# A change to a kernel

A Trainium2 kernel in raw Bass. Each change is traced through the code before it is run; then its result is given, and at the end why.

## The inputs

From the reference program:

~~~python
kernel_name = 'mk_cond_seq_d2_seqx_r8_a44a9b'
~~~

The reference program's inputs, by name, type and shape:

~~~text
x: float32 [16, 128, 128]
cond_1024: float32 [16, 128]
mask_BxS_bk1: bool [16, 128]
L0_cond_norm1_w: float32 [128]
L0_cond_film1_w: float32 [128, 256]
L0_cond_film1_b: float32 [256]
L0_cond_q_w: float32 [128, 128]
L0_cond_q_b: float32 [128]
L0_cond_k_w: float32 [128, 128]
L0_cond_k_b: float32 [128]
L0_cond_v_w: float32 [128, 128]
L0_cond_v_b: float32 [128]
L0_cond_proj_w: float32 [128, 128]
L0_cond_proj_b: float32 [128]
L0_cond_norm2_w: float32 [128]
L0_cond_film2_w: float32 [128, 256]
L0_cond_film2_b: float32 [256]
L0_cond_mlp_w1: float32 [128, 512]
L0_cond_mlp_b1: float32 [512]
L0_cond_mlp_w2: float32 [512, 128]
L0_cond_mlp_b2: float32 [128]
L1_cond_qkv_w: float32 [384, 128]
L1_cond_qkv_b: float32 [384]
L1_cond_proj_w: float32 [128, 128]
L1_cond_proj_b: float32 [128]
L1_cond_fc1_w: float32 [512, 128]
L1_cond_fc1_b: float32 [512]
L1_cond_fc2_w: float32 [128, 512]
L1_cond_fc2_b: float32 [128]
L1_cond_ada_w: float32 [768, 128]
L1_cond_ada_b: float32 [768]
~~~

## The kernel

This version passes the check below. Parts that the changes do not touch are left out, as marked.

~~~python
from contextlib import ExitStack
import concourse.bass as bass
from concourse import mybir
F32 = mybir.dt.float32
F32R = mybir.dt.float32r
BF16 = mybir.dt.bfloat16
I32 = mybir.dt.int32
ALU = mybir.AluOpType
ACT = mybir.ActivationFunctionType
AX = mybir.AxisListType
B, N, C = 16, 128, 128
H, HD = 16, 8
F = 4 * C
FC = F // C
G = 4
EPS = 1e-6
MASKED = -1e9
MASK_ROW, MAX_ROW = 1, 2
TILE = 32
LEAD = 7
_W = [("cond", B), ("film1", 2 * C), ("film2", 2 * C), ("cols0", 16), ("q", C), ("k", C), ("vt", C),
      ("proj", C), ("x_end", 0), ("mlp1", F), ("mlp2", F), ("m_end", 0), ("ada", 6 * C),
      ("cols1", 16), ("q1", C), ("k1", C), ("v1", C), ("proj1", C), ("fc1", F), ("fc2", F)]
W_AT, _n = {}, 0
for _name, _size in _W:
    W_AT[_name] = _n
    _n += _size
W_ALL = _n
_R = [("proj_b", C), ("mlp_b2", C), ("proj1_b", C), ("fc2_b", C), ("gate_b", 2 * C)]
# ... lines 30 to 33 left out
R_ALL = _n
def build(nc, x, weights, rows, mask, gates, out):
    with ExitStack() as ctx:
        def sb(name, shape, dt=F32):
            return ctx.enter_context(nc.sbuf_tensor(name, shape, dt))
        def sem(name):
            return ctx.enter_context(nc.semaphore(name))
        W = sb("W", [128, W_ALL])
        R = sb("R", [128, R_ALL])
        xs = sb("xs", [N, B, C])
        xb = sb("xb", [N, B, C])
        agg = sb("agg", [N, G, 2])
        mean = sb("mean", [N, 2, B])
# ... lines 47 to 60 left out
        pT0 = [sb(f"apT{u}", [N, G, N]) for u in range(2)]
        amax = sb("amax", [N, 2, G])
        aden = sb("aden", [N, 2, G])
        arden = sb("arden", [N, 2, G])
        wvp = sb("wvp", [C, C])
        bias_a = sb("bias_a", [N, C])
        bcol = sb("bcol", [C, N])
        hid = [sb(f"hid{u}", [128, FC, G, N]) for u in range(2)]
        gmul = [sb(f"gmul{u}", [N, G, C]) for u in range(2)]
        cond_e = sb("cond_e", [C, B])
        cond_s = sb("cond_s", [C, B])
        cond_r = sb("cond_r", [C, B])
        silu = sb("silu", [C, B])
        gate_rows = sb("gate_rows", [B, 2, C])
        gate = sb("gate", [N, B, 2, C])
        pbias1 = sb("pbias1", [N, C])
        bcol1 = sb("bcol1", [C, N])
        gtmp = sb("gtmp", [N, G, C])
        dtmp = gtmp[:, 2:4]
        mask_i = gate[:, 0:B // 2].rearrange("n b g c -> n (b g c)").bitcast(I32)
        mask_b = sb("mask_b", [128, B, N], BF16)
        mask_ri = sb("mask_ri", [B, N], I32)
        aug = sb("aug", [B, 3, N])
        aug_rows = nc.dram_tensor("aug_rows", (3, B, N), F32, kind="Internal").ap()
        spare = sb("spare", [N, 1])
        xc = [sb(f"xc{u}", [N, C]) for u in range(4)]
        hc = [sb(f"hc{u}", [C, G, N]) for u in range(2)]
        q_sb, k_sb = pT0
        q_pad = sb("q_pad", [128, 4, B, N])
        k_pad = sb("k_pad", [128, 4, B, N])
        vx = [sb(f"vx{u}", [N, G, 8 * 64]) for u in range(2)]
        nm = [sb(f"nm{u}", [N, 16]) for u in range(2)]
        nmT = [sb(f"nmT{u}", [16, N]) for u in range(2)]
        pT = [shared[:, 4 * u:4 * u + 4] for u in range(2)]
        oT = [sb(f"oT{u}", [128, 2, N]) for u in range(2)]
        rden = [sb(f"rden{u}", [N, 16]) for u in range(2)]
        on = [sb(f"on{u}", [N, 16, HD]) for u in range(2)]
        onT = [sb(f"onT{u}", [C, N]) for u in range(2)]
        attn = [sb(f"attn{u}", [N, C]) for u in range(2)]
        gated = [sb(f"gated{u}", [N, C]) for u in range(2)]
        ps = ctx.enter_context(nc.psum_tensor("ps", [128, 8, 512], F32))
        def bank(i):
            return ps[:, i, :].rearrange("p (g n) -> p g n", g=G)
        def w(name, size=C, at=0):
            a = W_AT[name] + at
            return W[:, a:a + size]
        def row(name, size=C, at=0):
            a = R_AT[name] + at
            return R[:, a:a + size]
        def col(name, j):
            return w(name, 1, j)
        COL = {"q_b": 0, "k_b": 1, "v_b": 2, "n1": 3, "n2": 4, "film1": 5, "film2": 7, "mlp_b1": 9}
        COL1 = {"ada": 0, "v_b": 6, "fc1": 7, "q_b": 11, "k_b": 12}
        names = """x_in0 x_in1 x_in2 x_in3 w_film w_attn0 w_ada w_mlp0 w_block1 rows_in mask_in mask_rin gate_out gate_in y_out
            ident_ok half_ok spare_ok stats_ok film_mm a_hd pb_mm gate_mm film_one film_ok silu_e silu_one silu_ok
            ada_mm ada_ok gate_ok  wvp_mm wvp_ok bias_ok bcol_ok pbias_ok pad_zero aug_ok aug_out aug_in maskb_ok c_vinit
            a_pow a_xn a_xn0 a_xb a_T a_h a_Q a_K a_V a_qT a_kT a_v a_S a_max a_exp a_PT a_pT a_PV a_rden a_res
            b_pow b_xn b_xb b_T b_h b_M1 b_gelu b_M2 b_res
            c_pow c_xb c_gp c_xc c_Tx c_h c_Q c_K c_V c_q c_k c_v c_qs c_ks
            c_S c_max c_NT c_nm c_nms0 c_nms1 c_T c_exp c_PV c_oT c_T2 c_rden c_on c_T3 c_onT c_pr c_at c_ga c_res c_st
            d_pow d_xn d_xb d_T d_h d_M1 d_gelu d_raw d_g0 d_M2 d_gm d_gp d_res""".split()
        s = {n: sem(n) for n in names}
        PER_GROUP = 2 * G + 2
        def stats_end(k, g):
            return PER_GROUP * (G * k + g + 1)
        UP = (2, 0, 1, 3)
        RAW = 3
        K_BANK = (7, 6, 6, 6)
        V_BANK = (4, 6, 6, 6)
        NT_BANK = {1: 6}
        block = ctx.enter_context(nc.Block())
        @block.sync
        def _(sp):
            sp.dma_start(xs[:, 0:G], x[:, 0:G]).then_inc(s["x_in0"], 16)
            for n, (a, b) in enumerate((("q", "x_end"), ("ada", "q1"), ("mlp1", "m_end"), ("q1", None))):
                a, b = W_AT[a], W_AT[b] if b else W_ALL
                sp.dma_start(W[:, a:b], weights[:, a:b]).then_inc(s[("w_attn0", "w_ada", "w_mlp0", "w_block1")[n]], 16)
                if n == 0:
                    for g in range(1, 4):
                        sp.dma_start(xs[:, G * g:G * g + G], x[:, G * g:G * g + G]).then_inc(s[f"x_in{g}"], 16)
            sp.wait_ge(s["pad_zero"], 4)
            sp.wait_ge(s["aug_ok"], 3)
            sp.dma_start(aug_rows.rearrange("k b n -> b k n"), aug[:]).then_inc(s["aug_out"], 16)
            sp.wait_ge(s["aug_out"], 16)
            for k, (to, at) in enumerate(((q_pad, MASK_ROW), (k_pad, MASK_ROW), (k_pad, MAX_ROW))):
                sp.dma_start(to[at:128:TILE].rearrange("r t b n -> r t (b n)"),
                             aug_rows[k].rearrange("b n -> (b n)").partition_broadcast(4).unsqueeze(1)
                             .broadcast_to((4, 4, B * N))).then_inc(s["aug_in"], 16)
            sp.wait_ge(s["gate_ok"], 1)
            sp.dma_start(gates, gate_rows[:].rearrange("b g c -> b (g c)")).then_inc(s["gate_out"], 16)
            sp.wait_ge(s["gate_out"], 16)
            sp.wait_ge(s["maskb_ok"], 1)
            sp.dma_start(gate[:], gates.rearrange("b f -> (b f)").partition_broadcast(128)).then_inc(s["gate_in"], 16)
            def spread(to, of, g, signal):
                sp.dma_start(to[0:128:TILE // HD, :, G * g:G * g + G], of[:]).then_inc(s[signal], 16)
            def spread_q(g):
                sp.wait_ge(s["c_q"], g + 1)
                spread(q_pad, q_sb, g, "c_qs")
            def spread_k(g):
                sp.wait_ge(s["c_k"], g + 1)
                spread(k_pad, k_sb, g, "c_ks")
            def shift(b):
                sp.wait_ge(s["c_nm"], b + 1)
                sp.dma_start(q_pad[MAX_ROW:128:TILE, :, b], nmT[b % 2][:]).then_inc(s["c_nms" + "01"[b % 2]], 16)
            spread_q(0)
            spread_k(0)
            for b in range(B):
                shift(b)
                if b + G < B and b % G == 0:
                    spread_q(b // G + 1)
                if b == 2 or G < b < B - G and b % G == 1:
                    spread_k(b // G + 1)
            for n, (b, size) in enumerate(((0, G), (G, G), (2 * G, G), (3 * G, 2), (3 * G + 2, 1), (3 * G + 3, 1))):
                sp.wait_ge(s["d_res"], n + 1)
                sp.dma_start(out[:, b:b + size], xs[:, b:b + size]).then_inc(s["y_out"], 16)
            sp.wait_ge(s["y_out"], 6 * 16)
        @block.tensor
        def _(pe):
            mm = nc.tensor.matmul
            def transposes(dst, src, signal, far=None):
                for j in range(G):
                    if far is not None and j == G // 2:
                        dst = far
                    ins = nc.tensor.transpose(dst[:, j], src[:, j], ident[:])
                ins.then_inc(signal, 1)
            def a_norm(g):
                pe.wait_ge(s["a_xn"], g + 1)
                if g == 0:
                    pe.wait_ge(s["a_xn0"], 1)
                transposes(bank(0), xn[g % 2], s["a_T"], bank(4 + 3 * g) if g < 2 else None)
            def a_qk(g, n):
                if n == 0:
                    pe.wait_ge(s["a_h"], g + 1)
                    if g < 2:
                        pe.wait_ge(s["a_hd"], g + 1)
                mm(ps[:, 1 + n, :], w("qk"[n]), hT[g % 2][:], start=True, stop=True).then_inc(s[("a_Q", "a_K")[n]], 1)
            def a_value(g):
                pe.wait_ge(s["wvp_ok"], 1)
                for j in range(G):
                    ins = mm(bank(3)[:, j], hT[g % 2][:, j], wvp[:], start=True, stop=True, skip_group_check=True)
                ins.then_inc(s["a_V"], 1)
            def a_scores(g):
                u = g % 2
                pe.wait_ge(s["a_qT"], g + 1)
                pe.wait_ge(s["a_kT"], g + 1)
                for j in range(G):
                    ins = mm(bank(4 + 3 * u)[:, j], qT[u][:, j], kT[u][:, j], start=True, stop=True, skip_group_check=True)
                ins.then_inc(s["a_S"], 1)
                pe.wait_ge(s["a_v"], g + 1)
            def a_turn(g):
                pe.wait_ge(s["a_exp"], G * (g + 1))
                transposes(bank(5), p0[g % 2], s["a_PT"])
            def a_weighted(g):
                pe.wait_ge(s["a_pT"], g + 1)
                if g:
                    pe.wait_ge(s["a_res"], G * g)
                for j in range(G):
                    ins = mm(bank(6)[:, j], pT0[g % 2][:, j], v0[g % 2][:, j], start=True, stop=True, skip_group_check=True)
                ins.then_inc(s["a_PV"], 1)
            def m_norm(p, g, t_bank):
                pe.wait_ge(s[p + "xn"], g + 1)
                if g:
                    pe.wait_ge(s[p + "h"], g)
                transposes(bank(t_bank), xn[g % 2], s[p + "T"])
            def m_up(p, g, w1, h_bank, chunks=range(FC), some=slice(None)):
                for f in chunks[some]:
                    if f == chunks[0]:
                        pe.wait_ge(s[p + "h"], g + 1)
                    if p == "b_" and g:
                        pe.wait_ge(s["b_gelu"], FC * (g - 1) + chunks.index(f) + 1)
                    if p == "d_" and g == 1 and f == RAW:
                        pe.wait_ge(s["d_g0"], 1)
                    if p == "d_" and g > 1:
                        pe.wait_ge(s["d_gelu"], FC * (g - 2) + chunks.index(f) + 1)
                    mm(ps[:, h_bank + f, :], w(w1, C, C * f), hT[g % 2][:], start=True, stop=True).then_inc(s[p + "M1"], 1)
            def m_down(p, g, w2, o_bank, js=range(G)):
                if p == "d_":
                    pe.wait_ge(s["d_gelu"], FC * g) if g else pe.wait_ge(s["d_g0"], 2)
                else:
                    pe.wait_ge(s["b_gelu"], FC * (g + 1))
                if p == "b_" and 0 < g < 3:
                    pe.wait_ge(s["b_res"], g)
                if p == "d_" and g > 1:
                    pe.wait_ge(s["d_gm"], g - 1)
                for j in js:
                    for f in range(FC):
                        ins = mm(bank(o_bank)[:, j], hid[g % 2][:, f, j], w(w2, C, C * f),
                                 start=(f == 0), stop=(f == FC - 1), skip_group_check=True)
                    if j == G - 1 or (p == "d_" and (j == G // 2 - 1 or g == 3 and j == 2)):
                        ins.then_inc(s[p + "M2"], 1)
            def turn_x(b):
                pe.wait_ge(s["c_xc"], b + 1)
                nc.tensor.transpose(ps[:, 6, N * (b % G):N * (b % G) + N], xc[b % 4][:], ident[:]).then_inc(s["c_Tx"], 1)
            def project_q(g):
                pe.wait_ge(s["c_h"], G * (g + 1))
                mm(ps[:, 6, :], w("q1"), hc[g % 2][:], start=True, stop=True).then_inc(s["c_Q"], 1)
            def project_k(g):
                mm(ps[:, K_BANK[g], :], w("k1"), hc[g % 2][:], start=True, stop=True).then_inc(s["c_K"], 1)
            def project_v(g):
                for j in range(G):
                    ins = mm(bank(V_BANK[g])[:, j], hc[g % 2][:, j], w("v1"), start=True, stop=True,
                             skip_group_check=True)
                ins.then_inc(s["c_V"], 1)
            def scores(b):
                if b % G == 0:
                    pe.wait_ge(s["c_qs"], 16 * (b // G + 1))
                    pe.wait_ge(s["c_ks"], 16 * (b // G + 1))
                if b:
                    pe.wait_ge(s["c_max"], 2 * b)
                if b > 1:
                    pe.wait_ge(s["c_exp"], 2 * (b - 2) + 1)
                for t in range(4):
                    for r in range(4):
                        some = slice(TILE * r, TILE * r + TILE)
                        ins = mm(bank(r)[:, t], q_pad[some, t, b], k_pad[some, t, b], start=True, stop=True,
                                 skip_group_check=True)
                ins.then_inc(s["c_S"], 1)
            def scores_t(b):
# ... lines 279 to 288 left out
                for t in range(4):
                    for r in range(4):
                        some = slice(TILE * r, TILE * r + TILE)
                        ins = mm(bank((0, 1, 4, 5)[r])[:, t], k_pad[some, t, b], q_pad[some, t, b], start=True, stop=True,
                                 skip_group_check=True)
                ins.then_inc(s["c_T"], 1)
            def turn_maxima(b):
                pe.wait_ge(s["c_max"], 2 * b + 2)
                nc.tensor.transpose(ps[0:16, NT_BANK.get(b, 7), 3 * N:4 * N], nm[b % 2][:], ident[:]).then_inc(s["c_NT"], 1)
            def weighted(b):
                pe.wait_ge(s["c_exp"], 2 * b + 2)
                pe.wait_ge(s["c_v"], b // G + 1)
                v = vx[b // G % 2][:, b % G].rearrange("n (e j s c) -> n e j s c", e=2, j=4, s=2)
                p = pT[b % 2].rearrange("n (e s) j q -> n e j s q", e=2)
                for e in range(2):
                    for s2 in range(2):
                        for j in range(4):
                            ins = mm(ps[32 * j:32 * j + 32, 4 + e, 0:N], v[:, e, j, s2], p[:, e, j, s2],
                                     start=(s2 == 0), stop=(s2 == 1), skip_group_check=True)
                    ins.then_inc(s["c_PV"], 1)
            def back_a(b):
                pe.wait_ge(s["c_oT"], b + 1)
                if b:
                    pe.wait_ge(s["c_at"], b - 1 if b < B - 2 else b)
                    pe.wait_ge(s["c_onT"], b)
                for e in range(2):
                    ins = nc.tensor.transpose(ps[:, 7, 128 * e:128 * e + 128], oT[b % 2][:, e], ident[:])
                ins.then_inc(s["c_T2"], 1)
            def back_b(b):
                pe.wait_ge(s["c_on"], b + 1)
                nc.tensor.transpose(ps[:, 7, 2 * N:3 * N], on[b % 2][:].rearrange("n h d -> n (h d)"), ident[:]).then_inc(s["c_T3"], 1)
            def back_c(b):
                pe.wait_ge(s["c_onT"], b + 1)
                pe.wait_ge(s["c_nm"], min(b + 4, B))
                mm(ps[:, 7, 3 * N:3 * N + C], onT[b % 2][:], w("proj1"), start=True, stop=True).then_inc(s["c_pr"], 1)
            def step(b):
                scores(b)
# ... lines 326 to 352 left out
            def spin(n):
                for _ in range(n):
                    mm(ps[:, 3, 0:C], ident[:], ident[:], start=True, stop=True)
# ... lines 356 to 364 left out
            pe.wait_ge(s["w_attn0"], 16)
            mm(ps[:, 6, 0:C], w("vt"), w("proj"), start=True, stop=True).then_inc(s["wvp_mm"], 1)
            pe.wait_ge(s["bcol_ok"], 1)
            mm(ps[:, 5, 0:C], bcol[:], w("proj"), start=True, stop=True).then_inc(s["wvp_mm"], 1)
            pe.wait_ge(s["w_ada"], 16)
            pe.wait_ge(s["silu_ok"], 1)
# ... lines 371 to 406 left out
            pe.wait_ge(s["bcol_ok"], 2)
            mm(ps[:, 7, 3 * C:4 * C], bcol1[:], w("proj1"), start=True, stop=True, skip_group_check=True)\
                .then_inc(s["pb_mm"], 1)
            m_down("b_", 0, "mlp2", 5)
            m_norm("b_", 2, 4)
            m_up("b_", 1, "mlp1", 0)
# ... lines 413 to 417 left out
            m_up("b_", 2, "mlp1", 0, some=slice(2, 4))
            m_down("b_", 1, "mlp2", 5)
            project_q(0)
            pe.wait_ge(s["pbias_ok"], 1)
# ... lines 422 to 428 left out
            pe.wait_ge(s["aug_in"], 3 * 16)
            pe.wait_ge(s["b_gelu"], FC * 4)
            scores(0)
            m_down("b_", 2, "mlp2", 5)
            pe.wait_ge(s["c_k"], 1)
            turn_maxima(0)
# ... lines 435 to 437 left out
            pe.wait_ge(s["c_nm"], 1)
            m_down("b_", 3, "mlp2", 7, (0, 1))
            scores_t(0)
            m_down("b_", 3, "mlp2", 7, (2, 3))
            pe.wait_ge(s["c_q"], 2)
            turn_maxima(1)
# ... lines 444 to 464 left out
            def raw_up(f):
                mm(ps[:, 6, :], w("fc1", C, C * f), hT[0][:], start=True, stop=True).then_inc(s["d_M1"], 1)
            for b in range(G, B):
                step(b)
                if b == B - 5:
                    pe.wait_ge(s["c_v"], B // G)
                    m_norm("d_", 0, 6)
                if b == B - 4:
                    pe.wait_ge(s["d_h"], 1)
                    raw_up(0)
                if b == B - 3:
                    pe.wait_ge(s["d_raw"], 1)
                    raw_up(1)
                if b == B - 2:
                    pe.wait_ge(s["d_raw"], 2)
                    m_norm("d_", 1, 6)
                if b == B - 1:
                    pe.wait_ge(s["d_h"], 2)
                    raw_up(2)
            pe.wait_ge(s["c_max"], 2 * B)
            mm(ps[:, RAW, :], w("fc1", C, C * RAW), hT[0][:], start=True, stop=True).then_inc(s["d_M1"], 1)
            back_b(B - 3)
            back_c(B - 4)
            weighted(B - 2)
            back_c(B - 3)
            scores_t(B - 1)
            back_a(B - 2)
            m_up("d_", 1, "fc1", 0, UP, slice(0, 1))
            pe.wait_ge(s["c_exp"], 2 * B - 1)
            m_up("d_", 1, "fc1", 0, UP, slice(1, 3))
            back_b(B - 2)
            weighted(B - 1)
            back_c(B - 2)
            pe.wait_ge(s["d_raw"], 3)
            m_norm("d_", 2, 6)
            back_a(B - 1)
            m_up("d_", 1, "fc1", 0, UP, slice(3, 4))
            back_b(B - 1)
            m_down("d_", 0, "fc2", 5, (0,))
            back_c(B - 1)
            m_down("d_", 0, "fc2", 5, (1, 2, 3))
            m_up("d_", 2, "fc1", 0, UP)
            m_norm("d_", 3, 6)
            pe.wait_ge(s["c_at"], B)
            m_down("d_", 1, "fc2", 7)
            m_up("d_", 3, "fc1", 0, UP)
            m_down("d_", 2, "fc2", 5)
            m_down("d_", 3, "fc2", 7, range(2))
            m_down("d_", 3, "fc2", 6, (2,))
            pe.wait_ge(s["d_gm"], 3)
            m_down("d_", 3, "fc2", 5, (3,))
        @block.scalar
        def _(act):
            a = nc.scalar.activation
            act.dma_start(W[:, 0:W_AT["q"]], weights[:, 0:W_AT["q"]]).then_inc(s["w_film"], 16)
            act.wait_ge(s["spare_ok"], 1)
            a(q_pad[:, 2].rearrange("p b n -> p (b n)"), spare[:].broadcast_to((N, B * N)), ACT.Copy)
            act.wait_ge(s["w_film"], 16)
            act.dma_start(R[:, :], rows.partition_broadcast(128)).then_inc(s["rows_in"], 16)
            a(cond_e[:], w("cond", B), ACT.Exp, scale=-1.0).then_inc(s["silu_e"], 1)
            a(q_pad[:, 3].rearrange("p b n -> p (b n)"), spare[:].broadcast_to((N, B * N)), ACT.Copy)\
                .then_inc(s["pad_zero"], 1)
            act.dma_start(mask_i, mask.rearrange("b n -> (b n)").partition_broadcast(128)).then_inc(s["mask_in"], 16)
            act.dma_start(mask_ri[:], mask).then_inc(s["mask_rin"], 16)
            def affine(p, g, k, src, js=range(G)):
                act.wait_ge(s[p + "T"], g + 1)
                for j in js:
                    b = G * g + j
                    ins = a(hT[g % 2][:, j], src[:, j], ACT.Identity, bias=shift[:, k, b:b + 1],
                            scale=scale[:, k, b:b + 1])
                if G - 1 in js or p == "a_":
                    ins.then_inc(s[p + "h"], 1)
            def a_kv(g):
                act.wait_ge(s["a_K"], g + 1)
                a(kT[g % 2][:], bank(2), ACT.Identity, bias=col("cols0", COL["k_b"])).then_inc(s["a_kT"], 1)
                act.wait_ge(s["a_V"], g + 1)
                a(v0[g % 2][:], bank(3), ACT.Copy).then_inc(s["a_v"], 1)
            def a_exp(g):
                u = g % 2
                act.wait_ge(s["a_max"], g + 1)
                for j in range(G):
                    a(p0[u][:, j], bank(4 + 3 * u)[:, j], ACT.Exp, bias=amax[:, u, j:j + 1],
                      accum_out=aden[:, u, j:j + 1]).then_inc(s["a_exp"], 1)
            act.wait_ge(s["film_ok"], 2)
# ... lines 549 to 554 left out
            for g in range(1, 4):
# ... lines 556 to 560 left out
                a_exp(g)
            def gelus(p, g, func, bcols, bat, h_bank, chunks=range(FC), some=slice(None)):
                for f in chunks[some]:
                    act.wait_ge(s[p + "M1"], FC * g + chunks.index(f) + 1)
                    if g > 1:
                        act.wait_ge(s[p + "M2"], (g - 1) * (2 if p == "d_" else 1))
                    a(hid[g % 2][:, f], bank(h_bank + f), func, bias=col(bcols, bat + f)).then_inc(s[p + "gelu"], 1)
            gelus("b_", 0, ACT.Gelu, "cols0", COL["mlp_b1"], 0)
            affine("b_", 1, 1, bank(4))
# ... lines 570 to 573 left out
            def front_h(b):
                act.wait_ge(s["c_Tx"], {0: G, G: LEAD + 1, LEAD + 1: LEAD + 3}.get(b, b + 1))
                act.wait_ge(s["ada_ok"], 1)
                a(hc[b // G % 2][:, b % G], bank(6)[:, b % G], ACT.Identity, bias=shift[:, 2, b:b + 1],
                  scale=scale[:, 2, b:b + 1]).then_inc(s["c_h"], 1)
            def front_k(g):
                act.wait_ge(s["c_K"], g + 1)
                if g:
                    act.wait_ge(s["c_ks"], 16 * g)
                a(k_sb[:], bank(K_BANK[g]), ACT.Identity, bias=col("cols1", COL1["k_b"])).then_inc(s["c_k"], 1)
            def front_v(g):
                act.wait_ge(s["c_V"], g + 1)
                v = ps[:, V_BANK[g], :].rearrange("n (a k d) -> n a k d", k=2, d=HD)
                slots = vx[g % 2][:].rearrange("n b (a z) -> n (b a) z", z=64)
                for k in range(2):
                    ins = a(slots[:, :, 48 * k:48 * k + HD], v[:, :, k], ACT.Copy)
                ins.then_inc(s["c_v"], 1)
            def weights_of(b, e):
                act.wait_ge(s["c_T"], b + 1)
                a(pT[b % 2][:, 2 * e:2 * e + 2], ps[:, 4 * e:4 * e + 2, :].rearrange("n r (t q) -> n r t q", t=4),
                  ACT.Exp, scale=HD ** -0.5).then_inc(s["c_exp"], 1)
            def turned_o(b):
                act.wait_ge(s["c_T3"], b + 1)
                if b:
                    act.wait_ge(s["c_pr"], b)
                a(onT[b % 2][:], ps[:, 7, 2 * N:3 * N], ACT.Copy).then_inc(s["c_onT"], 1)
            def back_o(b):
                for e in range(2):
                    act.wait_ge(s["c_PV"], 2 * b + e + 1)
                    ins = a(oT[b % 2][:, e], ps[:, 4 + e, 0:N], ACT.Copy)
                ins.then_inc(s["c_oT"], 1)
            def projected(b):
                act.wait_ge(s["c_pr"], b + 1)
                if b > 1:
                    act.wait_ge(s["c_ga"], b - 1)
                a(attn[b % 2][:], ps[:, 7, 3 * N:3 * N + C], ACT.Copy).then_inc(s["c_at"], 1)
            def step(b):
# ... lines 611 to 616 left out
                if b in (B - 4, B - 1):
                    affine("d_", (b - (B - 4)) // 3, 3, bank(6), (0, 1, 2))
                if b in (B - 3, B - 2):
                    raw(b - (B - 3))
# ... lines 621 to 634 left out
            def raw(f):
                act.wait_ge(s["d_M1"], f + 1)
                a(hid[0][:, f], bank(6), ACT.Identity, bias=col("cols1", COL1["fc1"] + f)).then_inc(s["d_raw"], 1)
            gelu = ACT.Gelu_apprx_tanh
            def d_gelus(g, some=slice(None)):
                gelus("d_", g, gelu, "cols1", COL1["fc1"], 0, UP, some)
# ... lines 641 to 660 left out
            a(spare[:], spare[:], gelu)
            act.wait_ge(s["d_M1"], FC)
            a(hid[0][:, RAW], bank(RAW), gelu, bias=col("cols1", COL1["fc1"] + RAW)).then_inc(s["d_g0"], 1)
            act.wait_ge(s["d_raw"], RAW)
            a(hid[0][:, 0:RAW], hid[0][:, 0:RAW], gelu).then_inc(s["d_g0"], 1)
            d_gelus(1)
            affine("d_", 2, 3, bank(6))
# ... lines 668 to 671 left out
        def _(dve):
# ... lines 673 to 677 left out
            def row_sums(k, g):
                base = stats_end(k, g) - PER_GROUP
                if base:
                    dve.wait_ge(s["stats_ok"], base)
                for j in range(G):
                    v.bn_stats(bn[:, j], xs[:, G * g + j]).then_inc(s["stats_ok"], 1)
            def statistics(k, g, rows=True):
                ok = s["stats_ok"]
                base = stats_end(k, g) - PER_GROUP
# ... lines 687 to 693 left out
                if k < 2:
                    v.tensor_tensor(mean_sq[:], agg[:, :, 0], agg[:, :, 0], ALU.mult).then_inc(ok, 1)
                    dve.wait_ge(ok, base + 2 * G + 1)
                    v.scalar_tensor_tensor(out=ve, in0=agg[:, :, 1], scalar=EPS, in1=mean_sq[:], op0=ALU.add, op1=ALU.add)\
                        .then_inc(ok, 1)
                else:
                    v.tensor_copy(mean[:, 0, G * g:G * g + G], agg[:, :, 0]).then_inc(ok, 1)
                    v.tensor_scalar(ve, agg[:, :, 1], EPS, None, ALU.add).then_inc(ok, 1)
            def d_norm(g, js=range(G)):
                dve.wait_ge(s["d_pow"], g + 1)
                if g > 1:
                    dve.wait_ge(s["d_T"], g - 1)
                for j in js:
                    b = G * g + j
                    ins = v.tensor_scalar(xn[g % 2][:, j], xs[:, b], mean[:, 1, b:b + 1], rstd[:, 3, b:b + 1],
                                          ALU.subtract, ALU.mult)
                if G - 1 in js:
                    ins.then_inc(s["d_xn"], 1)
            dve.wait_ge(s["x_in0"], 16)
            statistics(0, 0)
            dve.wait_ge(s["film_mm"], 1)
            for k, c in enumerate(("film1", "film2")):
                v.tensor_scalar(scale[:, k, :], ps[:, 7, 2 * B * k:2 * B * k + B], col("cols0", COL[c]), 1.0,
                                ALU.add, ALU.add).then_inc(s["film_one"], 1)
                v.tensor_scalar(shift[:, k, :], ps[:, 7, 2 * B * k + B:2 * B * k + 2 * B],
                                col("cols0", COL[c] + 1), None, ALU.add).then_inc(s["film_one"], 1)
            dve.wait_ge(s["film_one"], 4)
            for k, n in enumerate(("n1", "n2")):
                v.tensor_scalar(scale[:, k, :], scale[:, k, :], col("cols0", COL[n]), None, ALU.mult)\
                    .then_inc(s["film_ok"], 1)
            dve.wait_ge(s["silu_e"], 1)
            v.tensor_scalar(cond_s[:], cond_e[:], 1.0, None, ALU.add).then_inc(s["silu_one"], 1)
            dve.wait_ge(s["silu_one"], 1)
            v.reciprocal(cond_r[:], cond_s[:]).then_inc(s["silu_one"], 1)
            dve.wait_ge(s["silu_one"], 2)
            v.tensor_tensor(silu[:], w("cond", B), cond_r[:], ALU.mult).then_inc(s["silu_ok"], 1)
            dve.wait_ge(s["a_pow"], 1)
            for b in (2, 3):
                ins = v.tensor_scalar(xn[0][:, b], xs[:, b], rstd[:, 0, b:b + 1], None, ALU.mult)
            ins.then_inc(s["a_xn0"], 1)
            def a_q(g):
                dve.wait_ge(s["a_Q"], g + 1)
                v.tensor_scalar(qT[g % 2][:], bank(1), col("cols0", COL["q_b"]), C ** -0.5, ALU.add, ALU.mult)\
                    .then_inc(s["a_qT"], 1)
            def a_max(g):
                u = g % 2
                dve.wait_ge(s["a_S"], g + 1)
                v.tensor_reduce(amax[:, u, :], bank(4 + 3 * u), AX.X, ALU.max, negate=True).then_inc(s["a_max"], 1)
            def a_turn(g):
                dve.wait_ge(s["a_PT"], g + 1)
                v.tensor_copy(pT0[g % 2][:], bank(5)).then_inc(s["a_pT"], 1)
            def a_residual(g):
                u = g % 2
                dve.wait_ge(s["a_exp"], G * (g + 1))
                v.reciprocal(arden[:, u, :], aden[:, u, :]).then_inc(s["a_rden"], 1)
                dve.wait_ge(s["a_rden"], g + 1)
                dve.wait_ge(s["a_xb"], g + 1)
                dve.wait_ge(s["a_PV"], g + 1)
                for j in range(G):
                    b = G * g + j
                    v.scalar_tensor_tensor(out=xs[:, b], in0=bank(6)[:, j], scalar=arden[:, u, j:j + 1], in1=xb[:, b],
                                           op0=ALU.mult, op1=ALU.add).then_inc(s["a_res"], 1)
            def a_affine(g):
                dve.wait_ge(s["film_ok"], 2)
                dve.wait_ge(s["a_T"], g + 1)
                for j in (2, 3):
                    b = G * g + j
                    ins = v.tensor_scalar(hT[g][:, j], bank(4 + 3 * g)[:, j], scale[:, 0, b:b + 1], shift[:, 0, b:b + 1],
                                          ALU.mult, ALU.add)
                ins.then_inc(s["a_hd"], 1)
# ... lines 764 to 775 left out
            dve.wait_ge(s["rows_in"], 16)
            v.tensor_tensor(bias_a[:], ps[:, 5, 0:C], row("proj_b"), ALU.add).then_inc(s["bias_ok"], 1)
            dve.wait_ge(s["x_in2"], 16)
            statistics(0, 2)
# ... lines 780 to 784 left out
            v.tensor_tensor(gate_rows[:].rearrange("b g c -> b (g c)"), ps[0:B, 6, 2 * C:4 * C], row("gate_b", 2 * C)[0:B, :],
                            ALU.add).then_inc(s["gate_ok"], 1)
            for g in range(4):
                if g < 3:
# ... lines 789 to 799 left out
            def b_residual(g):
                b = G * g
                dve.wait_ge(s["b_M2"], g + 1)
                dve.wait_ge(s["b_xb"], g + 1)
                v.tensor_tensor(xs[:, b:b + G], bank(5 if g < 3 else 7), xb[:, b:b + G], ALU.add).then_inc(s["b_res"], 1)
                dve.wait_ge(s["b_res"], g + 1)
            def d_residual(g, j, n):
                b = G * g + j
                piece = max(j - 1, 0)
                dve.wait_ge(s["d_M2"], 2 * g + (2 if n == G else 1 + piece))
                rows = slice(j, j + n)
                o = bank({2: 6, 3: 5}.get(j, (5, 7)[g % 2]))[:, rows]
                v.tensor_tensor(gmul[g % 2][:, rows], o, gate[:, b:b + n, 1, :], ALU.mult).then_inc(s["d_gm"], 1)
                dve.wait_ge(s["d_gm"], g + 1 + piece)
                dve.wait_ge(s["d_xb"], b + n)
                v.tensor_tensor(xs[:, b:b + n], gmul[g % 2][:, rows], xb[:, b:b + n], ALU.add).then_inc(s["d_res"], 1)
            dve.wait_ge(s["pb_mm"], 1)
            v.tensor_tensor(pbias1[:], ps[:, 7, 3 * C:4 * C], row("proj1_b"), ALU.add).then_inc(s["pbias_ok"], 1)
            def front_x(b):
                dve.wait_ge(s["c_pow"], b // G + 1)
                if b > 3:
                    dve.wait_ge(s["c_Tx"], b - 3)
                v.tensor_scalar(xc[b % 4][:], xs[:, b], mean[:, 0, b:b + 1], rstd[:, 2, b:b + 1], ALU.subtract, ALU.mult)\
                    .then_inc(s["c_xc"], 1)
            def front_q(g):
                dve.wait_ge(s["c_Q"], g + 1)
                dve.wait_ge(s["maskb_ok"], 1)
                if g:
                    dve.wait_ge(s["c_qs"], 16 * g)
                v.scalar_tensor_tensor(out=q_sb[:], in0=bank(6), scalar=col("cols1", COL1["q_b"]),
                                       in1=mask_b[:, G * g:G * g + G], op0=ALU.add, op1=ALU.mult).then_inc(s["c_q"], 1)
            def maxima(b):
                dve.wait_ge(s["c_S"], b + 1)
                for e in range(2):
                    v.tensor_reduce(nm[b % 2][:, 8 * e:8 * e + 8],
                                    ps[:, 2 * e:2 * e + 2, :].rearrange("n r (t k) -> n (r t) k", t=4), AX.X, ALU.max,
                                    negate=True).then_inc(s["c_max"], 1)
            def turned_max(b):
                dve.wait_ge(s["c_NT"], b + 1)
                v.tensor_copy(nmT[b % 2][:], ps[0:16, NT_BANK.get(b, 7), 3 * N:4 * N]).then_inc(s["c_nm"], 1)
            def normalise(b):
                o = ps[:, 7, 0:256].rearrange("n (h z) -> n h z", z=16)
                dve.wait_ge(s["c_T2"], b + 1)
                v.reciprocal(rden[b % 2][:], o[:, :, HD]).then_inc(s["c_rden"], 1)
                dve.wait_ge(s["c_rden"], b + 1)
                v.tensor_tensor(on[b % 2][:], o[:, :, 0:HD], rden[b % 2][:].unsqueeze(2).broadcast_to((N, 16, HD)), ALU.mult)\
                    .then_inc(s["c_on"], 1)
            def next_statistics(b):
                dve.wait_ge(s["c_res"], b + 1)
                v.bn_stats(bn_c[:], xs[:, b]).then_inc(s["c_st"], 1)
                dve.wait_ge(s["c_st"], 4 * b + 1)
                v.bn_aggr(agg_c[:], bn_c[:]).then_inc(s["c_st"], 1)
                dve.wait_ge(s["c_st"], 4 * b + 2)
                v.tensor_scalar(var_eps[:, 3, b:b + 1], agg_c[:, 1:2], EPS, None, ALU.add).then_inc(s["c_st"], 1)
                v.tensor_copy(mean[:, 1, b:b + 1], agg_c[:, 0:1]).then_inc(s["c_st"], 1)
            def step(b):
                maxima(b)
                if b in (9, 10):
                    d_norm(0, (0, 1) if b == 9 else (2, 3))
                if b == B - 3:
                    d_norm(1)
                turned_max(b)
                normalise(b - 2)
                if b % G == 0 and b // G + 1 < B // G:
                    front_q(b // G + 1)
                if 0 <= b - 5:
                    next_statistics(b - 5)
            def turned_o(b):
                dve.wait_ge(s["c_T3"], b + 1)
                v.tensor_copy(onT[b % 2][:], ps[:, 7, 2 * N:3 * N]).then_inc(s["c_onT"], 1)
            def back_o(b):
                for e in range(2):
                    dve.wait_ge(s["c_PV"], 2 * b + e + 1)
                    ins = v.tensor_copy(oT[b % 2][:, e], ps[:, 4 + e, 0:N])
                ins.then_inc(s["c_oT"], 1)
            def projected(b):
                dve.wait_ge(s["c_pr"], b + 1)
                dve.wait_ge(s["c_ga"], b - 1)
                v.tensor_copy(attn[b % 2][:], ps[:, 7, 3 * N:3 * N + C]).then_inc(s["c_at"], 1)
# ... lines 879 to 885 left out
            for b in range(G, 2 * G):
                front_x(b)
            maxima(0)
            turned_max(0)
            b_residual(2)
            statistics(2, 2)
            maxima(1)
            front_q(1)
            turned_max(1)
            b_residual(3)
            for b in range(2, B):
                step(b)
                if b == 2:
                    statistics(2, 3)
            next_statistics(B - 5)
            back_o(B - 2)
            normalise(B - 2)
            next_statistics(B - 4)
            d_norm(2)
            turned_o(B - 2)
            back_o(B - 1)
            projected(B - 2)
            normalise(B - 1)
            next_statistics(B - 3)
            turned_o(B - 1)
            projected(B - 1)
            next_statistics(B - 2)
            next_statistics(B - 1)
            d_norm(3)
            for g in range(3):
                d_residual(g, 0, G)
            d_residual(3, 0, 2)
            d_residual(3, 2, 1)
            d_residual(3, 3, 1)
        @block.gpsimd
        def _(pool):
            p = nc.gpsimd
            p.memset(ident[:], 0.0).then_inc(s["ident_ok"], 1)
            pool.wait_ge(s["ident_ok"], 1)
            p.affine_select(out=ident[:], in_=ident[:], compare_op=ALU.not_equal, fill=1.0, base=0,
                            pattern=[[-1, 128]], channel_multiplier=1).then_inc(s["ident_ok"], 1)
            p.memset(aug[:, 2, :], 1.0).then_inc(s["aug_ok"], 1)
            p.memset(k_pad[:, 0:3].rearrange("p t b n -> p (t b n)"), 0.0).then_inc(s["pad_zero"], 1)
            def root(k, g, signal):
                if k < 3:
                    pool.wait_ge(s["stats_ok"], stats_end(k, g))
                else:
                    pool.wait_ge(s["c_st"], 4 * G * (g + 1))
                pool.wait_ge(s["half_ok"], 1)
                p.tensor_tensor(rstd[:, k, G * g:G * g + G], var_eps[:, k, G * g:G * g + G], half[:, 0:G], ALU.pow)\
                    .then_inc(signal, 1)
            def bias_add(g, bias, signal):
                b = G * g
                p.tensor_tensor(xb[:, b:b + G], xs[:, b:b + G], bias.unsqueeze(1).broadcast_to((N, G, C)), ALU.add)\
                    .then_inc(signal, 1)
            def norm(k, g, p_):
                root(k, g, s[p_ + "pow"])
                pool.wait_ge(s[p_ + "pow"], g + 1)
                if g > 1:
                    pool.wait_ge(s[p_ + "T"], g - 1)
                elif k == 1:
                    pool.wait_ge(s["a_T"], g + 3)
                for j in range(2 if k == 0 and g == 0 else G):
                    b = G * g + j
                    ins = p.tensor_scalar(xn[g % 2][:, j], xs[:, b], rstd[:, k, b:b + 1], 0.0, ALU.mult, ALU.add)
                ins.then_inc(s[p_ + "xn"], 1)
            norm(0, 0, "a_")
            pool.wait_ge(s["ident_ok"], 2)
            pool.wait_ge(s["w_film"], 16)
            p.tensor_scalar(bcol[:], ident[:], 0.0, col("cols0", COL["v_b"]), ALU.mult, ALU.add).then_inc(s["bcol_ok"], 1)
            norm(0, 1, "a_")
            pool.wait_ge(s["bias_ok"], 1)
            bias_add(0, bias_a[:], s["a_xb"])
            norm(0, 2, "a_")
# ... lines 960 to 962 left out
            bias_add(3, bias_a[:], s["a_xb"])
            pool.wait_ge(s["w_ada"], 16)
            p.tensor_scalar(bcol1[:], ident[:], 0.0, col("cols1", COL1["v_b"]), ALU.mult, ALU.add).then_inc(s["bcol_ok"], 1)
            pool.wait_ge(s["mask_rin"], 16)
            p.tensor_scalar(aug[:, 0, :], mask_ri[:], 1.0, 0.0, ALU.mult, ALU.add).then_inc(s["aug_ok"], 1)
            p.tensor_scalar(aug[:, 1, :], mask_ri[:], -MASKED, MASKED, ALU.mult, ALU.add).then_inc(s["aug_ok"], 1)
            for q in range(0, B, 4):
                ins = p.memset(k_pad[:, 3, q:q + 4].rearrange("p b n -> p (b n)"), 0.0)
            ins.then_inc(s["pad_zero"], 1)
            def clear_v(u):
                for b in range(G):
                    ins = p.memset(vx[u][:, b], 0.0)
                ins.then_inc(s["c_vinit"], 1)
            def next_bias(g):
                pool.wait_ge(s["a_res"], G * (g + 1))
                bias_add(g, row("mlp_b2"), s["b_xb"])
            pool.wait_ge(s["rows_in"], 16)
            clear_v(0)
            norm(1, 0, "b_")
# ... lines 982 to 984 left out
            clear_v(1)
            pool.wait_ge(s["mask_in"], 16)
            p.tensor_scalar(mask_b[:].rearrange("p b n -> p (b n)"), mask_i, 1.0, 0.0,
                            ALU.mult, ALU.add).then_inc(s["maskb_ok"], 1)
            norm(1, 3, "b_")
            next_bias(1)
            pool.wait_ge(s["c_vinit"], 2)
            for t in vx:
                for k in range(2):
# ... lines 994 to 996 left out
            def front_x(b):
                pool.wait_ge(s["c_pow"], b // G + 1)
                if b > 3:
                    pool.wait_ge(s["c_Tx"], b - 3)
                p.tensor_scalar(xc[b % 4][:], xs[:, b], mean[:, 0, b:b + 1], rstd[:, 2, b:b + 1], ALU.subtract, ALU.mult)\
                    .then_inc(s["c_xc"], 1)
            def prepare(b):
                p.tensor_tensor(gtmp[:, b % 2], gate[:, b, 0, :], pbias1[:], ALU.mult).then_inc(s["c_gp"], 1)
                pool.wait_ge(s["c_gp"], b + 1)
                p.tensor_tensor(xb[:, b], xs[:, b], gtmp[:, b % 2], ALU.add).then_inc(s["c_xb"], 1)
            def residual(b):
                pool.wait_ge(s["c_at"], b + 1)
                p.tensor_tensor(gated[b % 2][:], attn[b % 2][:], gate[:, b, 0, :], ALU.mult).then_inc(s["c_ga"], 1)
                pool.wait_ge(s["c_ga"], b + 1)
                pool.wait_ge(s["c_xb"], b + 1)
                p.tensor_tensor(xs[:, b], gated[b % 2][:], xb[:, b], ALU.add).then_inc(s["c_res"], 1)
            def d_bias(b):
                pool.wait_ge(s["c_res"], b + 1)
                if b > 1:
                    pool.wait_ge(s["d_xb"], b - 1)
                p.tensor_tensor(dtmp[:, b % 2], gate[:, b, 1, :], row("fc2_b"), ALU.mult).then_inc(s["d_gp"], 1)
                pool.wait_ge(s["d_gp"], b + 1)
                p.tensor_tensor(xb[:, b], xs[:, b], dtmp[:, b % 2], ALU.add).then_inc(s["d_xb"], 1)
            root(2, 0, s["c_pow"])
            pool.wait_ge(s["c_xc"], G)
            next_bias(2)
            next_bias(3)
            root(2, 1, s["c_pow"])
            pool.wait_ge(s["c_xc"], 2 * G)
            pool.wait_ge(s["gate_in"], 16)
            pool.wait_ge(s["pbias_ok"], 1)
            def finish_batch(b):
                if b % G == 0 and b:
                    root(3, b // G - 1, s["d_pow"])
                residual(b)
            for b in range(B):
                if b + LEAD + 1 < B:
                    if (b + LEAD + 1) % G == 0:
                        root(2, (b + LEAD + 1) // G, s["c_pow"])
                    front_x(b + LEAD + 1)
                prepare(b)
                if 0 <= b - 4:
                    finish_batch(b - 4)
                if 0 <= b - 5:
                    d_bias(b - 5)
            for b in range(B - 4, B):
                finish_batch(b)
                d_bias(b - 1)
            root(3, 3, s["d_pow"])
            d_bias(B - 1)
def kernel(**inputs):
    import numpy as np
    import concourse.bacc as bacc
    from concourse.bass_utils import run_bass_kernel_spmd
    a = {k: np.asarray(v) for k, v in inputs.items()}
    l0 = {k[8:]: v for k, v in a.items() if k.startswith("L0_cond_")}
    l1 = {k[8:]: v for k, v in a.items() if k.startswith("L1_cond_")}
    def columns(*vectors):
        cols = np.concatenate([v.reshape(-1, 128) for v in vectors]).T
        return np.concatenate([cols, np.zeros((128, 16 - cols.shape[1]), np.float32)], axis=1)
    r, d, t = np.meshgrid(np.arange(4), np.arange(HD), np.arange(4), indexing="ij")
    order = ((r // 2 * 8 + 2 * t + r % 2) * HD + d).reshape(-1)
    packed = {
        "cond": a["cond_1024"].T, "film1": l0["film1_w"], "film2": l0["film2_w"],
        "cols0": columns(l0["q_b"], l0["k_b"], l0["v_b"], l0["norm1_w"], l0["norm2_w"], l0["film1_b"],
                         l0["film2_b"], l0["mlp_b1"]),
        "q": l0["q_w"], "k": l0["k_w"], "vt": l0["v_w"].T, "proj": l0["proj_w"], "mlp1": l0["mlp_w1"],
        "mlp2": l0["mlp_w2"].reshape(FC, 128, C).transpose(1, 0, 2).reshape(128, F),
        "ada": l1["ada_w"].T,
        "cols1": columns(l1["ada_b"], l1["qkv_b"][2 * C:], l1["fc1_b"], l1["qkv_b"][order], l1["qkv_b"][C + order]),
        "q1": l1["qkv_w"][order].T, "k1": l1["qkv_w"][C + order].T, "v1": l1["qkv_w"][2 * C:].T,
        "proj1": l1["proj_w"].T, "fc1": l1["fc1_w"].T,
        "fc2": l1["fc2_w"].T.reshape(FC, 128, C).transpose(1, 0, 2).reshape(128, F),
    }
    ada_b = l1["ada_b"].reshape(6, C)
    in_map = {
        "x": np.ascontiguousarray(a["x"].transpose(1, 0, 2)),
        "weights": np.ascontiguousarray(np.concatenate([packed[n] for n, size in _W if size], axis=1)),
        "rows": np.concatenate([l0["proj_b"], l0["mlp_b2"], l1["proj_b"], l1["fc2_b"],
                                ada_b[2], ada_b[5]]),
        "mask": a["mask_BxS_bk1"].astype(np.int32),
    }
    nc = bacc.Bacc("TRN2", target_bir_lowering=False, num_devices=1)
    aps = [nc.dram_tensor(n, v.shape, mybir.dt.from_np(v.dtype), kind="ExternalInput").ap() for n, v in in_map.items()]
    gates = nc.dram_tensor("gates", (B, 2 * C), F32, kind="Internal").ap()
    out = nc.dram_tensor("out", (N, B, C), F32, kind="ExternalOutput").ap()
    build(nc, *aps, gates, out)
    result = run_bass_kernel_spmd(nc, [in_map], core_ids=[0])
    return np.ascontiguousarray(result.results[0]["out"].transpose(1, 0, 2))
~~~

## The check

Each version is built for the chip and then run in the instruction-level simulator with its race detector on. The run must end, and the outputs must be finite and agree with the reference within bounds. A version can fail by a data race, a semaphore race, a deadlock, NaN or inf, wrong values, a read of memory that it has not written, or a refusal by the build. The simulator fills memory that was never written with NaN and refuses most reads of bytes that still belong to an earlier tile. The race detector takes semaphore waits and drains, with what follows from them, as order. Queue order serves between TensorE's matmuls and transposes, except in the row-tile case below; on another engine it does not order a compute instruction's write after an earlier compute instruction's read, whatever the distance. It also counts as data races, when nothing orders them, two engines on one PSUM bank and 32-partition quadrant, reads included; two matmuls from different row tiles of one tiling mode into one bank and quadrant; and two Pool instructions in which different Q7 cores both read or both write the same 16 partitions, the cores being counted from each operand's start partition. A wait on an engine's compute instruction covers its earlier compute instructions. Most reads of SBUF or PSUM bytes last written under another tensor's name are refused, padding included.

## Change 1, to the kernel above

~~~diff
--- before.py
+++ after.py
@@ -91,6 +91,7 @@
         vx = [sb(f"vx{u}", [N, G, 8 * 64]) for u in range(2)]
         nm = [sb(f"nm{u}", [N, 16]) for u in range(2)]
         nmT = [sb(f"nmT{u}", [16, N]) for u in range(2)]
+        w2_last = k_pad[:, 0, 0:G].rearrange("p b n -> p (b n)")
         pT = [shared[:, 4 * u:4 * u + 4] for u in range(2)]
         oT = [sb(f"oT{u}", [128, 2, N]) for u in range(2)]
         rden = [sb(f"rden{u}", [N, 16]) for u in range(2)]
@@ -118,7 +119,7 @@
             b_pow b_xn b_xb b_T b_h b_M1 b_gelu b_M2 b_res
             c_pow c_xb c_gp c_xc c_Tx c_h c_Q c_K c_V c_q c_k c_v c_qs c_ks
             c_S c_max c_NT c_nm c_nms0 c_nms1 c_T c_exp c_PV c_oT c_T2 c_rden c_on c_T3 c_onT c_pr c_at c_ga c_res c_st
-            d_pow d_xn d_xb d_T d_h d_M1 d_gelu d_raw d_g0 d_M2 d_gm d_gp d_res""".split()
+            d_pow d_xn d_xb d_T d_h d_M1 d_gelu d_raw d_g0 d_M2 d_gm d_w2 d_gp d_res""".split()
         s = {n: sem(n) for n in names}
         PER_GROUP = 2 * G + 2
         def stats_end(k, g):
@@ -233,6 +234,12 @@
                     if p == "d_" and g > 1:
                         pe.wait_ge(s["d_gelu"], FC * (g - 2) + chunks.index(f) + 1)
                     mm(ps[:, h_bank + f, :], w(w1, C, C * f), hT[g % 2][:], start=True, stop=True).then_inc(s[p + "M1"], 1)
+            def down_last():
+                pe.wait_ge(s["d_w2"], 1)
+                for f in range(FC):
+                    ins = mm(bank(5)[:, 3], hid[1][:, f, 3], w2_last[:, C * f:C * f + C],
+                             start=(f == 0), stop=(f == FC - 1), skip_group_check=True)
+                ins.then_inc(s["d_M2"], 1)
             def m_down(p, g, w2, o_bank, js=range(G)):
                 if p == "d_":
                     pe.wait_ge(s["d_gelu"], FC * g) if g else pe.wait_ge(s["d_g0"], 2)
@@ -512,7 +519,7 @@
             m_down("d_", 3, "fc2", 7, range(2))
             m_down("d_", 3, "fc2", 6, (2,))
             pe.wait_ge(s["d_gm"], 3)
-            m_down("d_", 3, "fc2", 5, (3,))
+            down_last()
         @block.scalar
         def _(act):
             a = nc.scalar.activation
@@ -916,7 +923,9 @@
                 d_residual(g, 0, G)
             d_residual(3, 0, 2)
             d_residual(3, 2, 1)
-            d_residual(3, 3, 1)
+            dve.wait_ge(s["d_M2"], 4 * 2 + 1 + 1)
+            dve.wait_ge(s["d_xb"], B)
+            v.tensor_tensor(xs[:, B - 1], bank(5)[:, 3], xb[:, B - 1], ALU.add).then_inc(s["d_res"], 1)
         @block.gpsimd
         def _(pool):
             p = nc.gpsimd
@@ -1044,6 +1053,10 @@
                 d_bias(b - 1)
             root(3, 3, s["d_pow"])
             d_bias(B - 1)
+            pool.wait_ge(s["c_T"], B)
+            for f in range(FC):
+                ins = p.tensor_tensor(w2_last[:, C * f:C * f + C], w("fc2", C, C * f), gate[:, B - 1, 1, :], ALU.mult)
+            ins.then_inc(s["d_w2"], 1)
 def kernel(**inputs):
     import numpy as np
     import concourse.bacc as bacc
~~~

### Trace

1. The hunks in order.
 - A view `w2_last = k_pad[:, 0, 0:G]`, flattened to [128, 512]. No new allocation.
 - A new semaphore name, `d_w2`.
 - A new PE helper `down_last()`: waits `d_w2` >= 1, then four matmuls into `bank(5)[:, 3]` from `hid[1][:, f, 3]` and `w2_last`, then `d_M2` + 1.
 - The call `m_down("d_", 3, "fc2", 5, (3,))` becomes `down_last()`, still behind `pe.wait_ge(s["d_gm"], 3)`.
 - DVE: `d_residual(3, 3, 1)` becomes a wait on `d_M2` of `4 * 2 + 1 + 1`, a wait on `d_xb` of B, and one add from bank 5 and `xb[:, 15]` into `xs[:, 15]`, with `d_res` + 1.
 - Pool tail: waits `c_T` >= B, then four products of `w("fc2", C, C * f)` and `gate[:, B - 1, 1, :]` into `w2_last`, then `d_w2` + 1.

2. Shapes. `k_pad` is [128, 4, 16, 128], so `[:, 0, 0:4]` holds 4 * 128 = 512 adjacent fp32 columns per partition. `w2_last[:, C * f:C * f + C]` takes columns 0..127 for f = 0, 256..383 for f = 2 and 384..511 for f = 3. `FC` is 4, so the range is filled exactly. All Pool operands are fp32 in SBUF starting at partition 0, and none is in PSUM. The matmul output is [128, 128] in one bank, with `start` at f = 0 and `stop` at f = 3. These are legal.

3. Arithmetic. Is the gate constant over the partitions? `sp.dma_start(gate[:], gates...partition_broadcast(128))` gives each partition the same row, so `gate[p, 15, 1, c]` depends on c only. Scaling column c of fc2 by it equals scaling output column c. The bias part stays in `xb`, since `d_bias(15)` adds `gate * fc2_b` to `xs[:, 15]`. The new add therefore forms the same sum, apart from rounding.

4. Reuse of `k_pad`. Who else touches those columns late? `scores(b)` and `scores_t(b)` read `k_pad[some, t, b]`, and t = 0, b < 4 lies in the view. `scores_t` ends with `ins.then_inc(s["c_T"], 1)`, and b = 15 brings the count to 16. Part of `scores_t` is left out, but this increment is printed. The printed tail issues `scores_t(B - 1)` on PE after the step loop, so `c_T` >= 16 covers all earlier PE reads. The `spread_k(0)` DMA covers batches 0..3 and is awaited through `c_ks` in `scores(0)`. The later spreads write batches 4..15. The augmentation DMAs are covered by `pe.wait_ge(s["aug_in"], 3 * 16)`. The earlier memsets are behind `pad_zero`, through SP to `aug_in` to PE. The write is ordered.

5. Inputs of the Pool products. `gate_in` is awaited by Pool before `finish_batch`. Batch 15 of `gate` lies outside `mask_i`, which aliases only `gate[:, 0:8]`. The fc2 weights arrive with the `w_block1` DMA. The PE wait on it is not in the printed lines, but PE uses `w("q1")` of the same transfer long before `c_T` reaches 16. Does Pool wait in a cycle? `scores_t(15)` needs nothing from the Pool tail, so `d_w2` becomes 1.

6. Pool neighbours. The four products write disjoint columns, all from partition 0, so each Q7 core keeps its own partitions. `d_w2` sits on the last, and a wait on an engine's compute instruction covers its earlier compute instructions. `down_last` reads `w2_last` after that wait.

7. Waits lost with `m_down(..., (3,))`. It waited `d_gelu` >= FC * 3 = 12 and `d_gm` >= 2. The preceding `m_down("d_", 3, "fc2", 7, range(2))` already waits both on PE. Bank 5 was last read by DVE in `d_residual(2, 0, G)`. That read increments `d_gm` to 3, and `pe.wait_ge(s["d_gm"], 3)` stands before `down_last()`. The PSUM reuse is closed.

8. The DVE threshold. Which value does `d_M2` reach? In `m_down`, the increment happens for `j == G - 1 or (p == "d_" and (j == G // 2 - 1 or g == 3 and j == 2))`.
 - g = 0: calls (0,) and (1, 2, 3). j = 0 none, j = 1 gives 1, j = 2 none, j = 3 gives 2.
 - g = 1: j = 1 gives 3, j = 3 gives 4.
 - g = 2: j = 1 gives 5, j = 3 gives 6.
 - g = 3: `range(2)` gives 7 at j = 1, and `(2,)` gives 8 at j = 2.
 - `down_last()` increments once, on the last `ins` outside the loop over f: 9.

9. Does the old wait agree with 9? In `d_residual(3, 3, 1)`, `piece = max(3 - 1, 0)` = 2, and the threshold is 2 * 3 + 1 + 2 = 9. The two before are 2 * 3 + 1 + 0 = 7 for (0, 2) and 2 * 3 + 1 + 1 = 8 for (2, 1). The series was 7, 8, 9. The new expression is 4 * 2 + 1 + 1 = 10.

10. Could an unseen increment of `d_M2` supply the tenth? The "d_" down projections need `hid` from the fc1 stage, whose PE code is the printed tail after `raw_up`, and all their calls are printed. An earlier extra increment would let `d_residual(0, 0, G)`, which waits for 2, pass after j = 1 of group 0 while PE still writes bank 5. It would also shift 7, 8 and 9 each one early, which a passing version could not bear under the race detector. The maximum is 9.

11. Consequence. PE finishes `down_last()` and has no further instruction. DVE stays at `d_M2` >= 10, so its last add never issues and `d_res` stops at 5. SP, in its output loop at n = 5, waits `d_res` >= 6 forever. Pool and ACT do not increment `d_M2` in any printed line.

12. Remaining place: the DVE write of `xs[:, 15]` without the former `d_gm` wait. The DVE read in `d_norm(3)` goes through `d_xn`, the transposes, `d_h`, M1, gelu and `d_M2`. The Pool read in `d_bias(15)` goes through `d_xb` = 16. Order would exist, but the instruction is never reached.

13. Weighing. The new access to `k_pad` is ordered by `c_T`, bank 5 by `d_gm`, and the product is algebraically right. The one fault is certain on every schedule: a wait for 10 on a semaphore that ends at 9. The forecast is that the run stalls, with DVE on `d_M2` and SP on `d_res`.

Verdict before the run: it deadlocks (chance of passing: 2 in 100).

### Result

The version deadlocked.

~~~text
DeadlockException: Deadlock detected!
simulate(): machine quiescent with 5 timeline(s) still parked — deadlock:
  Core 0: DVE is stuck at I-2879 (EventSemaphore, just before kernel.py:928): d_M2 (Sem214) is 9 and must be >= 10. Everything found on this core that adds to it has run; PE I-1728 (Matmult, kernel.py:240) is the last in program order.
  Core 0: PL is stuck at I-3276 (EventSemaphore, just after kernel.py:1058): barrier_Pool_Activation_PE_DVE_SP_gather (Sem96) is 2 and must be >= 4. DVE I-3271 (Drain, just after kernel.py:928) would add 1, but comes 3 instructions after I-2879, where DVE is stuck; 1 more instruction would add to it.
  Core 0: SP is stuck at I-131 (DMACopy, kernel.py:176): d_res (Sem218) is 5 and must be >= 6. DVE I-2880 (TensorTensor, kernel.py:928) would add 1, but comes 1 instruction after I-2879, where DVE is stuck.
  Core 0: ACT is stuck at I-3268 (EventSemaphore, just after kernel.py:574): barrier_Pool_Activation_PE_DVE_SP_release (Sem97) is 0 and must be >= 1. PL I-3277 (EventSemaphore) would add 4, but comes 1 instruction after I-3276, where PL is stuck.
  Core 0: PE is stuck at I-3270 (EventSemaphore, just after kernel.py:240): barrier_Pool_Activation_PE_DVE_SP_release (Sem97) is 0 and must be >= 1. PL I-3277 (EventSemaphore) would add 4, but comes 1 instruction after I-3276, where PL is stuck.
~~~

## Trying a fix

Steps 8 and 9 found this fault: DVE is stuck with d_M2 at 9 against a wait for 10, and SP is stuck in consequence with d_res at 5 against 6. The line set off by the change is the wait with `4 * 2 + 1 + 1`. The repair has to ask for the ninth increment.

~~~diff
--- before.py
+++ after.py
@@ -924,5 +924,5 @@
             d_residual(3, 0, 2)
             d_residual(3, 2, 1)
-            dve.wait_ge(s["d_M2"], 4 * 2 + 1 + 1)
+            dve.wait_ge(s["d_M2"], 4 * 2 + 1)
             dve.wait_ge(s["d_xb"], B)
             v.tensor_tensor(xs[:, B - 1], bank(5)[:, 3], xb[:, B - 1], ALU.add).then_inc(s["d_res"], 1)
~~~

The ninth increment is the one on the last matmul of `down_last()`, so the wait for 9 can be met and still covers the whole result in bank 5. `d_res` then reaches 6 and SP can store the last row block. What remains is a hidden race on `k_pad`, the missing direct Pool wait for the fc2 weights, and rounding from scaled weights. The `c_T` wait orders the first two through PE, and the algebra is unchanged. Chance of passing: 88 in 100.

The patched version passed the check.

The run confirms that a wait for 9 is met and, in the simulator only as the version was not run on a chip, that the other hunks pass together; none was tested alone. The patch cures the fault and gives up nothing of the change. The forecast's "orders the first two through PE" is, for the fc2 weights, a guess at left-out lines: no PE wait on `w_block1` is printed.

## Why change 1 failed

The deciding rule comes from the code's arithmetic, confirmed by the message: a wait above the total of all increments can never be met. Before the change, `d_residual(3, 3, 1)` computed its threshold from group and piece, which kept it equal to the producer's count. A chip would hang too (not run); the Trainium skill's page "Debugging Trainium Hangs" lists unsatisfiable semaphore waits as a cause of hangs.

The trace in hindsight. The verdict before the run was right. Steps 8 and 9 decided it, and step 11 named the stalls of DVE and SP. Its statement that PE has no further instruction is false: the message shows PE parked after its last matmul at the closing barrier, where Pool and ACT are parked too.

Step 10 ruled out an unseen tenth increment by argument, since parts of the PE code are left out; the message settles it, since everything found that adds to `d_M2` had run. Step 5 noted that the PE wait for `w_block1` is not printed and leaned on the use of `w("q1")` instead. The patched version keeps the `k_pad` reuse, the Pool products and the dropped `d_gm` wait unchanged, so its pass supports steps 4 to 7 and 12 in the simulator only.

To carry over. When a helper call with a computed semaphore threshold is replaced by a hand-written wait, evaluate the old formula for that call and count every increment that the producer makes, then compare both with the new constant.
